# A change to a kernel

A Trainium2 kernel in raw Bass. Each change is traced through the code before it is run; then its result is given, and at the end why.

## The inputs

From the reference program:

~~~python
kernel_name = 'mk_flamingo_gated_d2_seqx_r4_2f59e6'
~~~

The reference program's inputs, by name, type and shape:

~~~text
x: float32 [8, 256, 1024]
ctx_4096: float32 [8, 256, 1024]
g_xattn: float32 [2]
g_ffn: float32 [2]
L0_ffn_g_codes: int32 [2752, 1024]
L0_ffn_g_absmax: float32 [2752, 16]
L0_ffn_g_lora_a: float32 [1024, 16]
L0_ffn_g_lora_b: float32 [16, 2752]
L0_ffn_u_codes: int32 [2752, 1024]
L0_ffn_u_absmax: float32 [2752, 16]
L0_ffn_u_lora_a: float32 [1024, 16]
L0_ffn_u_lora_b: float32 [16, 2752]
L0_ffn_d_codes: int32 [1024, 2752]
L0_ffn_d_absmax: float32 [1024, 43]
L0_ffn_d_lora_a: float32 [2752, 16]
L0_ffn_d_lora_b: float32 [16, 1024]
L1_ffn_W: float32 [1024, 1024]
L1_ffn_lora_A: float32 [32, 1024]
L1_ffn_lora_B: float32 [1024, 32]
L1_ffn_magnitude: float32 [1024]
~~~

## The kernel

This version passes the check below. Parts that the changes do not touch are left out, as marked.

~~~python
from contextlib import ExitStack
import numpy as np
import concourse.bass as bass
# ... lines 4 to 11 stand in the diff
P = 128
B, L, D = 8, 256, 1024
TILES = B * L // P
KD = D // P
BANK = 512
EPS = 1e-5
DFF, R0 = 2752, 16
PAIR = 2 * P
PAIRS = -(-DFF // PAIR)
DFF_PAD = PAIRS * PAIR
QBLK = 64
HEADS0 = 8
ROWS0 = L // HEADS0
TOPK = int(2 * np.log(L))
R1 = 32
HALVES = 2
UNITS = 12
TB = B * L // BANK
# ... lines 30 to 35 stand in the diff
       0.7229568362236023, 1.0]
def nf4_lines():
    out = []
    for j in (4, 5, 6, 7, 0, 1, 2, 3):
        s = NF4[2 * j + 1] - NF4[2 * j]
        o = NF4[2 * j] - 2 * j * s
        out.append((s, o) if j >= 4 else (-s, -o))
    return out
def pack_units():
    units = [(m, c, hf) for c in range(2) for m in (0, 1) for hf in range(2)]
    return units + [(2, c, hf) for c in range(2) for hf in range(2)]
FIRST = 1
def settler(passed):
# ... lines 49 to 58 stand in the diff
        def sb(name, shape, dt=F32):
            return [ctx.enter_context(nc.sbuf_tensor(f"{name}{h}", shape, dt)) for h in range(2)]
        def sem1(name):
            return ctx.enter_context(nc.semaphore(name))
        def sem(name):
            return [sem1(f"{name}{h}") for h in range(2)]
        c_in, eq, ek = sb("c_in", [P, D]), sb("eq", [P, D]), sb("ek", [P, D])
        ekT, cT, rS = sb("ekT", [P, D]), sb("cT", [P, D]), sb("rS", [P, D])
        kvm = sb("kvm", [P, P])
        st, mv, ve, rstd, nmr = sb("st", [P, 12]), sb("mv", [P, 2]), sb("ve", [P, 1]), sb("rstd", [P, 1]), sb("nmr", [P, 1])
        st2, mv2, ve2, rstd2, nmr2 = sb("st2", [P, 12]), sb("mv2", [P, 2]), sb("ve2", [P, 1]), sb("rstd2", [P, 1]), sb("nmr2", [P, 1])
        cm, ncm, ksum, rks = sb("cm", [P, 1]), sb("ncm", [P, 1]), sb("ksum", [P, 1]), sb("rks", [P, 1])
# ... lines 71 to 82 stand in the diff
        stats2_done, mv2_done, ve2_done, rstd2_done, nmr2_done = (sem1(n) for n in ("stats2_done", "mv2_done", "ve2_done", "rstd2_done", "nmr2_done"))
        xn_done, hi_done = sem1("xn_done"), sem1("hi_done")
# ... lines 85 to 103 stand in the diff
                        for h in range(2):
                            pool.wait_ge(mvd, 2 * b + h + 1)
                            settle(pool)
                            pool.tensor_scalar(ve_[h][:], mv_[h][:, 1:2], EPS, None, ALU.add).then_inc(ved, 1)
                            pool.wait_ge(ved, 2 * b + h + 1)
# ... lines 109 to 116 stand in the diff
                        act.wait_ge(out_mm[h], b + FIRST)
                        settle(act)
                        act.activation(eq[h][:], X[:, b * 2 + h, :], ACT.Exp, scale=rstd[h][:], bias=nmr[h][:]).then_inc(eq_done, 1)
                        act.wait_ge(ekT_mm[h], b + FIRST)
                        act.wait_ge(rks_done[h], b + FIRST)
                        act.wait_ge(ncm_done, 2 * b + h + 1)
                        act.activation(ek[h][:], c_in[h][:], ACT.Exp, bias=ncm[h][:], accum_out=ksum[h][:]).then_inc(ek_done, 1)
                    for h in range(2):
                        act.wait_ge(kv_mm[h], b + FIRST)
                        act.wait_ge(cT_mm, 2 * b + h + 1)
                        act.activation(cT[h][:], psT[h][:], ACT.Copy).then_inc(cT_done, 1)
                    for h in range(2):
                        act.wait_ge(xnT_mm[h], b + FIRST)
                        act.wait_ge(nmr2_done, 2 * b + h + 1)
                        settle(act)
                        act.activation(xn[h][:], X[:, b * 2 + h, :], ACT.Identity, scale=rstd2[h][:], bias=nmr2[h][:]).then_inc(xn_done, 1)
# ... lines 133 to 144 stand in the diff
                        pe.wait_ge(ctx_in[h], b * 16 + 16)
                        for k in range(KD):
                            mm = pe.transpose(psT[h][:, k * P:(k + 1) * P], c_in[h][:, k * P:(k + 1) * P], ident[:])
                        mm.then_inc(cT_mm, 1)
                    for h in range(2):
                        pe.wait_ge(t1_done[h], b + FIRST)
                        pe.wait_ge(eq_done, 2 * b + h + 1)
                        for n in range(2):
                            mm = pe.matmul(psS[h][:, n * BANK:(n + 1) * BANK], blk[:], eq[h][:, n * BANK:(n + 1) * BANK], start=True, stop=True)
                        mm.then_inc(sums_done, 1)
                    for h in range(2):
# ... lines 156 to 159 left out
                        mm.then_inc(ekT_mm[h], 1)
                    for h in range(2):
# ... lines 162 to 164 left out
                        mm.then_inc(kv_mm[h], 1)
                    for h in range(2):
# ... lines 167 to 170 left out
                        mm.then_inc(out_mm[h], 1)
                    for h in range(2):
# ... lines 173 to 175 left out
                        mm.then_inc(xnT_mm[h], 1)
            @block.vector
            def _(dve):
                for used in (*rks_done, *lo_done, *t1_done):
                    dve.sem_inc(used, FIRST)
                def stats(b, h, st_, mv_, sd, md):
                    settle(dve)
                    for n in range(2):
                        dve.bn_stats(st_[h][:, 6 * n:6 * n + 6], X[:, b * 2 + h, n * BANK:(n + 1) * BANK]).then_inc(sd, 1)
                    dve.wait_ge(sd, 4 * b + 2 * h + 2)
                    settle(dve)
                    dve.bn_aggr(mv_[h][:], st_[h][:]).then_inc(md, 1)
# ... lines 188 to 194 stand in the diff
                        stats(b, h, st, mv, stats_done, mv_done)
                        dve.wait_ge(ctx_in[h], b * 16 + 16)
                        dve.reduce_max(cm[h][:], c_in[h][:], AX.X).then_inc(cmax_done, 1)
                        dve.wait_ge(cmax_done, 2 * b + h + 1)
                        dve.tensor_scalar(ncm[h][:], cm[h][:], -1.0, None, ALU.mult).then_inc(ncm_done, 1)
                        offset(b, h, mv, rstd, nmr, rstd_done, nmr_done)
                    for h in range(2):
                        dve.wait_ge(ek_done, 2 * b + h + 1)
                        dve.reciprocal(rks[h][:], ksum[h][:]).then_inc(rks_done[h], 1)
                        dve.wait_ge(ekT_mm[h], b + 1 + FIRST)
                        dve.tensor_copy(ekT[h][:], psT[h][:]).then_inc(ekT_done, 1)
                    for h in range(2):
                        dve.wait_ge(sums_done, 2 * b + h + 1)
                        dve.reciprocal(rS[h][:], psS[h][:]).then_inc(rS_done, 1)
                        dve.wait_ge(rks_done[h], b + 1 + FIRST)
                        dve.wait_ge(kv_mm[h], b + 1 + FIRST)
                        dve.scalar_tensor_tensor(kvm[h][:], psT[h][:, 0:P], rks[h][:], blk[:], ALU.mult, ALU.mult).then_inc(kvm_done, 1)
                    for h in range(2):
                        dve.wait_ge(rS_done, 2 * b + h + 1)
                        dve.wait_ge(out_mm[h], b + 1 + FIRST)
                        dve.tensor_tensor(rS[h][:], psS[h][:], rS[h][:], ALU.mult).then_inc(t1_done[h], 1)
                        dve.wait_ge(t1_done[h], b + 1 + FIRST)
                        dve.scalar_tensor_tensor(X[:, b * 2 + h, :], rS[h][:], tg[:, 0:1], X[:, b * 2 + h, :], ALU.mult, ALU.add).then_inc(x_done, 1)
                        dve.wait_ge(x_done, 2 * b + h + 1)
                        stats(b, h, st2, mv2, stats2_done, mv2_done)
# ... lines 220 to 229 stand in the diff
    OPS = 7
    RING = 3
    with ExitStack() as ctx:
        def sb(name, shape, dt=F32):
            return ctx.enter_context(nc.sbuf_tensor(name, shape, dt))
        def sem(name):
            return ctx.enter_context(nc.semaphore(name))
        codes = [sb(f"codes{s}", [P, BANK], I32) for s in range(RING)]
        absm = [sb(f"absm{s}", [P, BANK]) for s in range(RING)]
        line_all = sb("lines", [P, NL, BANK])
        line = [line_all[:, j, :] for j in range(NL)]
        wt = [sb(f"wt{s}", [P, BANK]) for s in range(2)]
# ... lines 242 to 247 left out
        rel = [sb(f"rel{s}", [P, BANK]) for s in range(2)]
        LROWS = 96
        lora_a = sb("lora_a", [LROWS, 3, D], HALF)
        lora_bf = sb("lora_bf", [LROWS, 3, PAIR])
        lora_b = sb("lora_b", [LROWS, 3, PAIR], HALF)
        la_f = line_all[0:LROWS, 0:6, :].rearrange("p (m t) n -> p m (t n)", m=3)
        ps_lora = [ctx.enter_context(nc.psum_tensor(f"ps_lora{s}", [P, BANK], F32)) for s in range(2)]
        ps_ring = [ctx.enter_context(nc.psum_tensor(f"ps_ring{s}", [P, BANK], F32)) for s in range(6)]
        codes_in = [sem(f"codes_in{s}") for s in range(RING)]
        absm_in = [sem(f"absm_in{s}") for s in range(RING)]
        la_in, la_hi, la_done = sem("la_in"), sem("la_hi"), sem("la_done")
        lb_in, lb_hi, lb_done = sem("lb_in"), sem("lb_hi"), sem("lb_done")
        line_done, line_used = sem("line_done"), sem("line_used")
        scaled, wt_done, whi_done, wlo_done = sem("scaled"), sem("wt_done"), sem("whi_done"), sem("wlo_done")
        lora_mm = sem("lora_mm")
        up_mm, rel_done, mul_done, hidhi_done, hidlo_done = (sem(n) for n in ("up_mm", "rel_done", "mul_done", "hidhi_done", "hidlo_done"))
        down_mm, acc_done = sem("down_mm"), sem("acc_done")
# ... lines 265 to 272 left out
        with nc.Block() as block:
            @block.sync
            def _(sp):
                sp.dma_start(la_f, io["lora_a"]).then_inc(la_in, 16)
                def load(j, u, first=False):
                    g = unit_no(j, u)
                    s = u % RING
                    if not first:
                        sp.wait_ge(scaled, g - RING + 1)
                    sp.dma_start(codes[s][:], io["codes"][j, u]).then_inc(codes_in[s], 16)
                    for half in range(2):
                        sp.dma_start(absm[s][half * QBLK:(half + 1) * QBLK, :],
                                     io["absmax"][j, u, half].partition_broadcast(QBLK)).then_inc(absm_in[s], 16)
                def load_lora(j, first=False):
                    if not first:
                        sp.wait_ge(lora_mm, j * UNITS)
                    sp.dma_start(lora_bf[:], io["lora_b"][j]).then_inc(lb_in, 16)
                load_lora(0, first=True)
                for u in range(UNITS):
                    load(0, u, first=u < RING)
                with sp.Fori(1, PAIRS) as j:
                    load_lora(j)
                    for u in range(UNITS):
                        load(j, u)
            @block.scalar
# ... lines 298 to 304 stand in the diff
                    for k, (slope, off) in enumerate(lines_of):
                        if not first:
                            act.wait_ge(line_used, (g - 1) * OPS + (OPS if k in (0, 4) else k if k < 4 else k - 1))
                        act.activation(
                            line[k], codes[u % RING][:], ACT.Copy, bias=off, scale=slope).then_inc(line_done, 1)
                def w_hi(j, u):
                    g = unit_no(j, u)
                    act.wait_ge(wt_done, g + 1)
                    act.activation(dest(u, 0), wt[u % 2][:], ACT.Copy).then_inc(whi_done, 1)
                def relu(j, c, t):
                    n = j * 2 * TB + c * TB + t
                    act.wait_ge(up_mm, n + 1)
                    act.activation(rel[t % 2][:], ps_ring[2 * (t % 2)][:], ACT.Relu).then_inc(rel_done, 1)
                def h_hi(j, c, t):
                    n = j * 2 * TB + c * TB + t
# ... lines 320 to 326 stand in the diff
                    lines(0, u, first=u == 0)
                    if u:
                        w_hi(0, u - 1)
                def pair(j, more):
                    for c in range(2):
                        for t in range(TB):
# ... lines 333 to 343 left out
                            elif more:
                                w_hi(j + 1, t - 1)
                                lines(j + 1, t)
                    if more:
                        for s in range(4):
                            w_hi(j + 1, 3 + s)
                            lines(j + 1, 4 + s)
                with act.Fori(0, PAIRS - 1) as j:
                    pair(j, True)
                pair(PAIRS - 1, False)
            @block.vector
            def _(dve):
# ... lines 356 to 364 stand in the diff
                    for base in (0, 4):
                        for k in range(1, 4):
                            dve.wait_ge(line_done, g * NL + base + k + 1)
# ... lines 368 to 377 left out
                    dve.tensor_tensor(wt[u % 2][:], line[0], line[4], ALU.subtract).then_inc(line_used, 1)
                    n += 1
# ... lines 380 to 389 stand in the diff
                    dve.tensor_tensor(dest(u, 1), wt[u % 2][:], dest(u, 0), ALU.subtract).then_inc(wlo_done, 1)
# ... lines 391 to 397 stand in the diff
                    dve.tensor_tensor(hid_lo[c][:, t * BANK:(t + 1) * BANK], rel[t % 2][:], hid_hi[c][:, t * BANK:(t + 1) * BANK],
                                      ALU.subtract).then_inc(hidlo_done, 1)
                def accumulate(j, n):
# ... lines 401 to 409 stand in the diff
                    if u:
                        w_lo(0, u - 1)
                def pair(j, more):
# ... lines 413 to 428 left out
                    for s in range(4):
                        for n in range(8 * s, 8 * s + 8):
                            if n == 0:
                                dve.wait_ge(acc_done, j * 2 * TILES + FIRST)
# ... lines 433 to 440 left out
            def _(pe):
# ... lines 442 to 522 left out
def phase_autocorrelation(nc, io, res):
    settle = settler(res["passed"])
    X, ident, tg, mhalf = (res[k] for k in ("X", "ident", "tg", "mhalf"))
    CB = BANK
    CH = CB // P
    U = 4
    N = B * 2
    c_d = io["ctx"].rearrange("b (t p) n -> b p t n", p=P)
    with ExitStack() as ctx:
        def sb(name, shape, dt=F32):
            return ctx.enter_context(nc.sbuf_tensor(name, shape, dt))
        def sem(name):
            return ctx.enter_context(nc.semaphore("a_" + name))
        fwd, inv, last = sb("fwd", [P, 2, 3, 2, P]), sb("inv", [P, 5, L]), sb("last", [P, P])
        half_gate = sb("half_gate", [P, 1])
        c_in = [sb(f"a_ctx{s}", [P, 2, D]) for s in range(2)]
# ... lines 539 to 550 left out
        const_in, gate_done = sem("const_in"), sem("gate_done")
        ctx_in = [sem(f"ctx_in{s}") for s in range(2)]
# ... lines 553 to 557 left out
        wT_mm, wT_done, ws_mm, wprod_done, wprod_comb, out_mm, x_done = (sem(n) for n in ("wT_mm", "wT_done", "ws_mm", "wprod_done", "wprod_comb", "out_mm", "x_done"))
        with nc.Block() as block:
            @block.sync
            def _(sp):
                sp.dma_start(fwd[:], io["fwd"]).then_inc(const_in, 16)
                sp.dma_start(inv[:], io["inv"]).then_inc(const_in, 16)
                sp.dma_start(last[:], io["last"]).then_inc(const_in, 16)
                for s in range(2):
                    sp.dma_start(c_in[s][:], c_d[s]).then_inc(ctx_in[s], 16)
                sp.dma_start(res["w1"][:], io["w1"]).then_inc(res["w1_in"], 16)
                with sp.Fori(1, B // 2) as m:
                    for s in range(2):
                        sp.wait_ge(out_mm, 4 * m - 2 + 2 * s + FIRST)
                        sp.dma_start(c_in[s][:], c_d[2 * m + s]).then_inc(ctx_in[s], 16)
            @block.gpsimd
            def _(pool):
                def rstd_of(batch):
                    pool.wait_ge(mv_done, 2 * batch + 2)
                    settle(pool)
                    pool.tensor_scalar(ve[:], mv[:, :, 1], EPS, None, ALU.add).then_inc(ve_done, 1)
                    pool.wait_ge(ve_done, batch + 1)
                    pool.tensor_tensor(rstd[:], ve[:], mhalf[:].to_broadcast([P, 2]), ALU.pow).then_inc(rstd_done, 1)
                def corr_diff(n):
                    pool.wait_ge(prod_done, 4 * n + 4)
                    pool.tensor_tensor(t_ir[:], t_ir[:], t_ri[:], ALU.subtract).then_inc(prod_diff, 1)
                def out_comb(n):
                    for k, (a, b_, op) in enumerate(((e_ri, e_ir, ALU.subtract), (n_rr, n_ii, ALU.add), (n_ri, n_ir, ALU.subtract))):
                        pool.wait_ge(wprod_done, 8 * n + (4, 6, 8)[k] + FIRST)
                        pool.tensor_tensor(a[:], a[:], b_[:], op).then_inc(wprod_comb, 1)
                rstd_of(0)
                corr_diff(0)
                def units(m, more):
                    for r in range(U):
                        n = U * m + r
                        if r % 2 == 0 and (more or r == 0):
                            rstd_of(2 * m + r // 2 + 1)
                        if more or r < U - 1:
                            corr_diff(n + 1)
                        out_comb(n)
                with pool.Fori(0, N // U - 1) as m:
                    units(m, True)
                units(N // U - 1, False)
            @block.scalar
            def _(act):
# ... lines 602 to 624 left out
                def units(m, more):
# ... lines 626 to 639 left out
            def _(pe):
# ... lines 641 to 707 left out
                def units(m, more):
# ... lines 709 to 724 left out
            def _(dve):
# ... lines 726 to 790 left out
                def add(n, m, r):
                    cb = r % 2
                    dve.wait_ge(out_mm, n + 1 + FIRST)
                    for t in range(2):
                        dst = X[:, U * m + 2 * (r // 2) + t, cb * CB:(cb + 1) * CB]
# ... lines 796 to 802 left out
                def units(m, more):
# ... lines 804 to 818 left out
def phase_dora_linear(nc, io, res):
    settle = settler(res["passed"])
    X, ident, tg, mhalf, E, w_in, stored = (res[k] for k in ("X", "ident", "tg", "mhalf", "w1", "w1_in", "stored"))
    out_d = io["out"].rearrange("b (h p) n -> b h p n", p=P)
    with ExitStack() as ctx:
        def sb(name, shape, dt=F32):
            return ctx.enter_context(nc.sbuf_tensor("d_" + name, shape, dt))
        def sb2(name, shape, dt=F32):
            return [sb(f"{name}{h}", shape, dt) for h in range(2)]
        def sem(name):
            return ctx.enter_context(nc.semaphore("d_" + name))
# ... lines 830 to 841 stand in the diff
        lora_mm, E_done, norm_done, rnorm_done, scaled = (sem(n) for n in ("lora_mm", "E_done", "norm_done", "rnorm_done", "scaled"))
        wT_mm, whi_done, wlo_done, gain_done, row_mm, row_done = (sem(n) for n in ("wT_mm", "whi_done", "wlo_done", "gain_done", "row_mm", "row_done"))
        stats_done, mv_done, ve_done, rstd_done, nmr_done, xn_done, hi_done = (
            sem(n) for n in ("stats_done", "mv_done", "ve_done", "rstd_done", "nmr_done", "xn_done", "hi_done"))
        T_mm, lo_done, out_mm, prod_done, x_done = (sem2(n) for n in ("T_mm", "lo_done", "out_mm", "prod_done", "x_done"))
        def following(b, h, steps):
            return b + (h + steps) // 2, (h + steps) % 2
        with nc.Block() as block:
            @block.sync
            def _(sp):
                for dst, name in ((la, "lora1_a"), (lb, "lora1_b"), (mag, "mag")):
                    sp.dma_start(dst[:], io[name]).then_inc(small_in, 16)
                with sp.Fori(0, B) as b:
                    for h in range(2):
                        sp.wait_ge(x_done[h], 2 * b + 2)
                        sp.dma_start(out_d[b, h], X[:, 2 * b + h, :]).then_inc(stored, 16)
                sp.wait_ge(stored, 16 * TILES)
            @block.gpsimd
            def _(pool):
                def rstd_of(b, h):
                    pool.wait_ge(mv_done, 2 * b + h + 1)
                    settle(pool)
                    pool.tensor_scalar(ve[h][:], mv[h][:, 1:2], EPS, None, ALU.add).then_inc(ve_done, 1)
                    pool.wait_ge(ve_done, 2 * b + h + 1)
                    pool.tensor_tensor(rstd[h][:], ve[h][:], mhalf[:], ALU.pow).then_inc(rstd_done, 1)
                for h in range(2):
                    rstd_of(0, h)
                for o in range(KD):
                    pool.wait_ge(norm_done, o + 1)
                    pool.tensor_tensor(rnorm[:, o:o + 1], norm2[:, o:o + 1], mhalf[:], ALU.pow).then_inc(rnorm_done, 1)
                with pool.Fori(1, B) as b:
                    for h in range(2):
                        rstd_of(b, h)
            @block.scalar
            def _(act):
                def normed(b, h):
                    act.wait_ge(T_mm[h], b + FIRST)
                    act.wait_ge(nmr_done, 2 * b + h + 1)
                    settle(act)
                    act.activation(xn[h][:], X[:, 2 * b + h, :], ACT.Identity, scale=rstd[h][:], bias=nmr[h][:]).then_inc(xn_done, 1)
                def high(b, h):
                    act.wait_ge(out_mm[h], 2 * b + FIRST)
                    act.wait_ge(T_mm[h], b + 1 + FIRST)
                    act.activation(x_hi[h][:], psT[h][:], ACT.Copy, scale=LN_SCALE).then_inc(hi_done, 1)
                for h in range(2):
                    normed(0, h)
                for o in range(KD + 1):
                    if o < KD:
                        act.wait_ge(E_done, o + 1)
                        if o:
                            act.wait_ge(norm_done, o)
                        act.activation(sq[:], E[:, o, :], ACT.Square, accum_out=norm2[:, o:o + 1]).then_inc(norm_done, 1)
                    if o >= 1:
                        act.wait_ge(wT_mm, o)
                        act.activation(w_hi[:, :, (o - 1) * P:o * P], psT[(o - 1) % 2][:].rearrange("p (k t) -> p k t", k=KD),
                                       ACT.Copy, scale=W_SCALE).then_inc(whi_done, 1)
                def batch(b, more):
                    for h in range(2):
                        if more or h == 0:
                            high(*following(b, h, 1))
                        if more:
                            normed(*following(b, h, 2))
                high(0, 0)
                with act.Fori(0, B - 1) as b:
                    batch(b, True)
                batch(B - 1, False)
            @block.tensor
            def _(pe):
# ... lines 910 to 961 left out
            def _(dve):
# ... lines 963 to 976 left out
                def add(b, h):
# ... lines 978 to 990 left out
                for o in range(KD + 2):
# ... lines 992 to 997 left out
                    if o >= 2:
                        dve.wait_ge(whi_done, o - 1)
                        cols = slice((o - 2) * P, (o - 1) * P)
                        dve.scalar_tensor_tensor(w_lo[:, :, cols], psT[(o - 2) % 2][:].rearrange("p (k t) -> p k t", k=KD), W_SCALE,
                                                 w_hi[:, :, cols], ALU.mult, ALU.subtract).then_inc(wlo_done, 1)
# ... lines 1003 to 1013 left out
                with dve.Fori(0, B - 1) as b:
                    batch(b, True)
                batch(B - 1, False)
def build(nc, io):
    with ExitStack() as ctx:
        def sb(name, shape, dt=F32):
            return ctx.enter_context(nc.sbuf_tensor(name, shape, dt))
        res = {"X": sb("X", [P, TILES, D]), "ident": sb("ident", [P, P]), "blk": sb("blk", [P, P]),
# ... lines 1022 to 1027 stand in the diff
            phase_linear_attention(nc, io, res)
            phase_nf4_ffn(nc, io, res)
        res["w1"], res["w1_in"] = sb("w1", [P, KD, D]), ctx.enter_context(nc.semaphore("w1_in"))
        phase_autocorrelation(nc, io, res)
        phase_dora_linear(nc, io, res)
def layouts(inputs):
    a = {k: np.asarray(v) for k, v in inputs.items()}
    padf = DFF_PAD - DFF
    kk = KD // 2
# ... lines 1037 to 1046 stand in the diff
    for u, (m, c, hf) in enumerate(units):
        if m < 2:
            cc, ss = gate_up[m]
            codes[:, u] = cc[:, c, :, hf].transpose(0, 3, 2, 1).reshape(PAIRS, P, BANK)
            absmax[:, u] = ss[:, c, :, hf].transpose(0, 3, 2, 1).reshape(PAIRS, 2, BANK)
        else:
            codes[:, u] = dc[hf, :, :, c].transpose(1, 2, 0)
# ... lines 1054 to 1072 stand in the diff
        "x": a["x"], "ctx": a["ctx_4096"], "g_xattn": a["g_xattn"], "g_ffn": a["g_ffn"],
        "ident": np.eye(P, dtype=np.float32), "blk": np.kron(np.eye(P // ROWS0), np.ones((ROWS0, ROWS0))).astype(np.float32),
        "codes": codes, "absmax": absmax, "lora_a": lora_a, "lora_b": lora_b,
    }
    return {k: np.ascontiguousarray(v) for k, v in arrays.items()}
def kernel(**inputs):
# ... lines 1079 to 1081 left out
    arrays, io = {}, {}
    for name, arr in layouts(inputs).items():
        arrays[f"in_{name}"] = arr
        io[name] = nc.dram_tensor(f"in_{name}", arr.shape, mybir.dt.from_np(arr.dtype), kind="ExternalInput").ap()
    io["out"] = nc.dram_tensor("out_0", (B, L, D), F32, kind="ExternalOutput").ap()
# ... lines 1087 to 1089 left out
~~~

## The check

Each version is built for the chip and then run in the instruction-level simulator with its race detector on. The run must end, and the outputs must be finite and agree with the reference within bounds. A version can fail by a data race, a semaphore race, a deadlock, NaN or inf, wrong values, a read of memory that it has not written, or a refusal by the build. The simulator fills memory that was never written with NaN and refuses most reads of bytes that still belong to an earlier tile. The race detector takes semaphore waits and drains, with what follows from them, as order. Queue order serves between TensorE's matmuls and transposes, except in the row-tile case below; on another engine it does not order a compute instruction's write after an earlier compute instruction's read, whatever the distance. It also counts as data races, when nothing orders them, two engines on one PSUM bank and 32-partition quadrant, reads included; two matmuls from different row tiles of one tiling mode into one bank and quadrant; and two Pool instructions in which different Q7 cores both read or both write the same 16 partitions, the cores being counted from each operand's start partition. A wait on an engine's compute instruction covers its earlier compute instructions. Most reads of SBUF or PSUM bytes last written under another tensor's name are refused, padding included.

## Change 1, to the kernel above

~~~diff
--- before.py
+++ after.py
@@ -4,8 +4,7 @@
 from concourse import mybir
 F32 = mybir.dt.float32
 I32 = mybir.dt.int32
-HALF = mybir.dt.bfloat16
-FINE = mybir.dt.float16
+HALF = mybir.dt.float16
 ALU = mybir.AluOpType
 ACT = mybir.ActivationFunctionType
 AX = mybir.AxisListType
@@ -30,6 +29,7 @@
 BIG = 3.0e38
 W_SCALE = 2.0 ** 12
 LN_SCALE = 2.0 ** 6
+WMAX, ABMAX, HMAX = 2.0 ** 13, 2.0 ** 13, 2.0 ** 15
 NF4 = [-1.0, -0.6961928009986877, -0.5250730514526367, -0.39491748809814453, -0.28444138169288635,
        -0.18477343022823334, -0.09105003625154495, 0.0, 0.07958029955625534, 0.16093020141124725,
        0.2461123019456863, 0.33791524171829224, 0.44070982933044434, 0.5626170039176941,
@@ -49,10 +49,109 @@
     def settle(engine):
         engine.sem_inc(passed, 1)
     return settle
+def phase_prepare(nc, io, res):
+    X, ident, blk, tg, mhalf, gates, x_in = (res[k] for k in ("X", "ident", "blk", "tg", "mhalf", "gates", "x_in"))
+    x_d = io["x"].rearrange("b (h p) n -> b h p n", p=P)
+    NQ, NA, NB = io["bound_q"].shape[-1], KD, DFF_PAD // P
+    TINY = 1e-30
+    with ExitStack() as ctx:
+        def sb(name, shape, dt=F32):
+            return ctx.enter_context(nc.sbuf_tensor("p_" + name, shape, dt))
+        def sem(name):
+            return ctx.enter_context(nc.semaphore("p_" + name))
+        q, a, b = sb("q", [P, 3, NQ]), sb("a", [P, 3, NA, R0]), sb("b", [P, 3, NB, R0])
+        a_rows, b_cols = sb("a_rows", [P, 3, NA]), sb("b_cols", [P, 3, NB])
+        own, every, norms = sb("own", [P, 12]), sb("every", [P, 12]), sb("norms", [P, 12])
+        top, diag, ones, half = sb("top", [9, 1]), sb("diag", [9, 9]), sb("ones", [P, P]), sb("half", [P, 1])
+        M, N, rM, rN, ab, rab, abp, ratio, nn = (sb(n, [P, k]) for n, k in (
+            ("M", 3), ("N", 3), ("rM", 3), ("rN", 3), ("ab", 2), ("rab", 2), ("abp", 1), ("ratio", 3), ("nn", 1)))
+        ps_top = ctx.enter_context(nc.psum_tensor("ps_top", [9, P], F32))
+        ps_all = ctx.enter_context(nc.psum_tensor("ps_all", [P, 12], F32))
+        bound_in, const_in, gates_in, const_set = sem("bound_in"), sem("const_in"), sem("gates_in"), sem("const_set")
+        squared, step, top_mm, all_mm, norms_done, tanh_done = (sem(n) for n in ("squared", "step", "top_mm", "all_mm", "norms_done", "tanh_done"))
+        OWN, DIAG, EVERY = 6, 8, 9
+        with nc.Block() as block:
+            @block.sync
+            def _(sp):
+                for dst, name in ((q, "bound_q"), (a, "bound_a"), (b, "bound_b")):
+                    sp.dma_start(dst[:], io[name]).then_inc(bound_in, 16)
+                sp.dma_start(ident[:], io["ident"]).then_inc(const_in, 16)
+                sp.dma_start(blk[:], io["blk"]).then_inc(const_in, 16)
+                for n, g in enumerate(("g_xattn", "g_ffn")):
+                    sp.dma_start(gates[:, 2 * n:2 * n + 2], io[g].partition_broadcast(P)).then_inc(gates_in, 16)
+                for h in range(2):
+                    sp.dma_start(X[:, h, :], x_d[0, h]).then_inc(x_in[h], 16)
+            @block.gpsimd
+            def _(pool):
+                pool.memset(mhalf[:], -0.5).then_inc(const_set, 1)
+                pool.memset(half[:], 0.5).then_inc(const_set, 1)
+                pool.memset(ones[:], 1.0).then_inc(const_set, 1)
+                pool.wait_ge(const_set, 3)
+                pool.wait_ge(step, EVERY)
+                pool.tensor_tensor(norms[:], every[:], half[:].to_broadcast([P, 12]), ALU.pow).then_inc(norms_done, 1)
+            @block.scalar
+            def _(act):
+                act.wait_ge(bound_in, 48)
+                for t in (q, a, b):
+                    act.activation(t[:], t[:], ACT.Square).then_inc(squared, 1)
+                act.wait_ge(gates_in, 32)
+                act.activation(tg[:], gates[:], ACT.Tanh).then_inc(tanh_done, 1)
+            @block.tensor
+            def _(pe):
+                pe.wait_ge(const_in, 32)
+                pe.wait_ge(step, OWN)
+                pe.matmul(ps_top[:], own[:, 0:9], ident[:], start=True, stop=True).then_inc(top_mm, 1)
+                pe.wait_ge(const_set, 3)
+                pe.matmul(ps_all[:, 9:12], ones[:], own[:, 9:12], start=True, stop=True)
+                pe.wait_ge(step, DIAG)
+                pe.matmul(ps_all[:, 0:9], ones[0:9, :], diag[:], start=True, stop=True).then_inc(all_mm, 1)
+            @block.vector
+            def _(dve):
+                dve.wait_ge(squared, 3)
+                dve.reduce_max(own[:, 0:3], q[:], AX.X).then_inc(step, 1)
+                dve.reduce_sum(a_rows[:], a[:], AX.X).then_inc(step, 1)
+                dve.reduce_sum(b_cols[:], b[:], AX.X).then_inc(step, 1)
+                dve.wait_ge(step, 3)
+                dve.reduce_max(own[:, 3:6], a_rows[:], AX.X).then_inc(step, 1)
+                dve.reduce_max(own[:, 6:9], b_cols[:], AX.X).then_inc(step, 1)
+                dve.reduce_sum(own[:, 9:12], a_rows[:], AX.X).then_inc(step, 1)
+                dve.wait_ge(top_mm, 1)
+                dve.reduce_max(top[:], ps_top[:], AX.X).then_inc(step, 1)
+                dve.wait_ge(step, 7)
+                dve.tensor_scalar(diag[:], ident[0:9, 0:9], top[:], None, ALU.mult).then_inc(step, 1)
+                dve.wait_ge(all_mm, 1)
+                dve.tensor_copy(every[:], ps_all[:]).then_inc(step, 1)
+                dve.wait_ge(norms_done, 1)
+                max_q, max_a, max_b, norm_a = (norms[:, 3 * k:3 * k + 3] for k in range(4))
+                dve.tensor_tensor(M[:], max_a, max_b, ALU.mult).then_inc(step, 1)
+                dve.tensor_tensor(N[:], norm_a, max_b, ALU.mult).then_inc(step, 1)
+                dve.reduce_max(ab[:], norms[:, 3:9].rearrange("p (s m) -> p s m", s=2), AX.X).then_inc(step, 1)
+                dve.wait_ge(step, 12)
+                dve.scalar_tensor_tensor(M[:], max_q, TINY, M[:], ALU.max, ALU.add).then_inc(step, 1)
+                dve.tensor_scalar(ratio[:], max_q, D ** 0.5, TINY, ALU.mult, ALU.max).then_inc(step, 1)
+                dve.tensor_scalar(ab[:], ab[:], TINY, None, ALU.max).then_inc(step, 1)
+                dve.wait_ge(step, 15)
+                dve.tensor_tensor(N[:], ratio[:], N[:], ALU.add).then_inc(step, 1)
+                dve.reciprocal(rM[:], M[:]).then_inc(step, 1)
+                dve.reciprocal(rab[:], ab[:]).then_inc(step, 1)
+                dve.tensor_tensor(abp[:], ab[:, 0:1], ab[:, 1:2], ALU.mult).then_inc(step, 1)
+                dve.wait_ge(step, 19)
+                dve.reciprocal(rN[:], N[:]).then_inc(step, 1)
+                dve.tensor_tensor(nn[:], N[:, 0:1], N[:, 1:2], ALU.mult).then_inc(step, 1)
+                dve.tensor_scalar(res["w_scale"][:], rM[:], WMAX, None, ALU.mult).then_inc(step, 1)
+                dve.tensor_scalar(res["ab_scale"][:], rab[:], ABMAX, None, ALU.mult).then_inc(step, 1)
+                dve.wait_ge(step, 23)
+                dve.tensor_scalar(res["lora_gain"][:], res["w_scale"][:], abp[:], ABMAX ** -2, ALU.mult, ALU.mult).then_inc(step, 1)
+                dve.tensor_tensor(ratio[:], M[:], rN[:], ALU.mult).then_inc(step, 1)
+                dve.scalar_tensor_tensor(nn[:], M[:, 2:3], D / (WMAX * HMAX), nn[:], ALU.mult, ALU.mult).then_inc(step, 1)
+                dve.wait_ge(step, 26)
+                dve.scalar_tensor_tensor(res["hid_gain"][:], ratio[:, 0:1], HMAX / (D * WMAX ** 2 * LN_SCALE ** 2), ratio[:, 1:2], ALU.mult, ALU.mult).then_inc(step, 1)
+                dve.wait_ge(tanh_done, 1)
+                dve.tensor_tensor(res["ffn_gain"][:], nn[:], tg[:, 2:3], ALU.mult).then_inc(step, 1)
+                dve.wait_ge(step, 28)
 def phase_linear_attention(nc, io, res):
     settle = settler(res["passed"])
-    X, xT_hi, xT_lo, ident, blk, tg, mhalf, gates = (
-        res[k] for k in ("X", "xT_hi", "xT_lo", "ident", "blk", "tg", "mhalf", "gates"))
+    X, xT_hi, xT_lo, ident, blk, tg, mhalf = (res[k] for k in ("X", "xT_hi", "xT_lo", "ident", "blk", "tg", "mhalf"))
     x_d = io["x"].rearrange("b (h p) n -> b h p n", p=P)
     c_d = io["ctx"].rearrange("b (h p) n -> b h p n", p=P)
     with ExitStack() as ctx:
@@ -71,12 +170,9 @@
         xn = sb("xn", [P, D])
         psS = [ctx.enter_context(nc.psum_tensor(f"psS{h}", [P, D], F32)) for h in range(2)]
         psT = [ctx.enter_context(nc.psum_tensor(f"psT{h}", [P, D], F32)) for h in range(2)]
-        const_in = ctx.enter_context(nc.semaphore("const_in"))
-        gates_in = ctx.enter_context(nc.semaphore("gates_in"))
-        mhalf_set = ctx.enter_context(nc.semaphore("mhalf_set"))
-        tanh_done = ctx.enter_context(nc.semaphore("tanh_done"))
-        x_in, ctx_in, rks_done, ekT_mm, kv_mm, out_mm, t1_done, xnT_mm, lo_done = (
-            sem(n) for n in ("x_in", "ctx_in", "rks_done", "ekT_mm", "kv_mm", "out_mm", "t1_done", "xnT_mm", "lo_done"))
+        x_in = res["x_in"]
+        ctx_in, rks_done, ekT_mm, kv_mm, out_mm, t1_done, xnT_mm, lo_done = (
+            sem(n) for n in ("ctx_in", "rks_done", "ekT_mm", "kv_mm", "out_mm", "t1_done", "xnT_mm", "lo_done"))
         stats_done, mv_done, ve_done, rstd_done, nmr_done = (sem1(n) for n in ("stats_done", "mv_done", "ve_done", "rstd_done", "nmr_done"))
         cmax_done, ncm_done, eq_done, ek_done, sums_done, rS_done = (sem1(n) for n in ("cmax_done", "ncm_done", "eq_done", "ek_done", "sums_done", "rS_done"))
         cT_mm, cT_done, ekT_done, kvm_done, x_done = (sem1(n) for n in ("cT_mm", "cT_done", "ekT_done", "kvm_done", "x_done"))
@@ -85,19 +181,15 @@
         with nc.Block() as block:
             @block.sync
             def _(sp):
-                sp.dma_start(ident[:], io["ident"]).then_inc(const_in, 16)
-                sp.dma_start(blk[:], io["blk"]).then_inc(const_in, 16)
-                for n, g in enumerate(("g_xattn", "g_ffn")):
-                    sp.dma_start(gates[:, 2 * n:2 * n + 2], io[g].partition_broadcast(P)).then_inc(gates_in, 16)
-                with sp.Fori(0, B) as b:
+                for h in range(2):
+                    sp.dma_start(c_in[h][:], c_d[0, h]).then_inc(ctx_in[h], 16)
+                with sp.Fori(1, B) as b:
                     for h in range(2):
                         sp.wait_ge(ekT_mm[h], b + FIRST)
                         sp.dma_start(X[:, b * 2 + h, :], x_d[b, h]).then_inc(x_in[h], 16)
                         sp.dma_start(c_in[h][:], c_d[b, h]).then_inc(ctx_in[h], 16)
             @block.gpsimd
             def _(pool):
-                pool.memset(mhalf[:], -0.5).then_inc(mhalf_set, 1)
-                pool.wait_ge(mhalf_set, 1)
                 with pool.Fori(0, B) as b:
                     for mv_, ve_, rs_, mvd, ved, rsd in ((mv, ve, rstd, mv_done, ve_done, rstd_done),
                                                         (mv2, ve2, rstd2, mv2_done, ve2_done, rstd2_done)):
@@ -109,8 +201,6 @@
                             pool.tensor_tensor(rs_[h][:], ve_[h][:], mhalf[:], ALU.pow).then_inc(rsd, 1)
             @block.scalar
             def _(act):
-                act.wait_ge(gates_in, 32)
-                act.activation(tg[:], gates[:], ACT.Tanh).then_inc(tanh_done, 1)
                 with act.Fori(0, B) as b:
                     for h in range(2):
                         act.wait_ge(nmr_done, 2 * b + h + 1)
@@ -133,12 +223,11 @@
                     for h in range(2):
                         act.wait_ge(xnT_mm[h], b + 1 + FIRST)
                         settle(act)
-                        act.activation(xT_hi[:, :, bass.ds(b * L + h * P, P)], psT[h][:].rearrange("p (k t) -> p k t", k=KD), ACT.Copy).then_inc(hi_done, 1)
+                        act.activation(xT_hi[:, :, bass.ds(b * L + h * P, P)], psT[h][:].rearrange("p (k t) -> p k t", k=KD), ACT.Copy, scale=LN_SCALE).then_inc(hi_done, 1)
             @block.tensor
             def _(pe):
                 for used in (*ekT_mm, *out_mm, *kv_mm, *xnT_mm):
                     pe.sem_inc(used, FIRST)
-                pe.wait_ge(const_in, 32)
                 with pe.Fori(0, B) as b:
                     for h in range(2):
                         pe.wait_ge(lo_done[h], b + FIRST)
@@ -188,7 +277,6 @@
                 def offset(b, h, mv_, rs_, nm_, rsd, nmd):
                     dve.wait_ge(rsd, 2 * b + h + 1)
                     dve.scalar_tensor_tensor(nm_[h][:], mv_[h][:, 0:1], -1.0, rs_[h][:], ALU.mult, ALU.mult).then_inc(nmd, 1)
-                dve.wait_ge(tanh_done, 1)
                 with dve.Fori(0, B) as b:
                     for h in range(2):
                         dve.wait_ge(x_in[h], b * 16 + 16)
@@ -220,10 +308,11 @@
                         offset(b, h, mv2, rstd2, nmr2, rstd2_done, nmr2_done)
                     for h in range(2):
                         dve.wait_ge(hi_done, 2 * b + h + 1)
-                        dve.tensor_tensor(xT_lo[:, :, bass.ds(b * L + h * P, P)], psT[h][:].rearrange("p (k t) -> p k t", k=KD),
-                                          xT_hi[:, :, bass.ds(b * L + h * P, P)], ALU.subtract).then_inc(lo_done[h], 1)
+                        dve.scalar_tensor_tensor(xT_lo[:, :, bass.ds(b * L + h * P, P)], psT[h][:].rearrange("p (k t) -> p k t", k=KD), LN_SCALE,
+                                                 xT_hi[:, :, bass.ds(b * L + h * P, P)], ALU.mult, ALU.subtract).then_inc(lo_done[h], 1)
 def phase_nf4_ffn(nc, io, res):
-    X, xT_hi, xT_lo, tg = (res[k] for k in ("X", "xT_hi", "xT_lo", "tg"))
+    X, xT_hi, xT_lo = (res[k] for k in ("X", "xT_hi", "xT_lo"))
+    w_scale, ab_scale, lora_gain, hid_gain, ffn_gain = (res[k] for k in ("w_scale", "ab_scale", "lora_gain", "hid_gain", "ffn_gain"))
     units = pack_units()
     lines_of = nf4_lines()
     NL = len(lines_of)
@@ -298,7 +387,7 @@
             def _(act):
                 def lora_parts(j):
                     act.wait_ge(lb_in, j * 16 + 16)
-                    act.activation(lora_b[:], lora_bf[:], ACT.Copy).then_inc(lb_hi, 1)
+                    act.activation(lora_b[:], lora_bf[:], ACT.Copy, scale=ab_scale[0:LROWS, 1:2]).then_inc(lb_hi, 1)
                 def lines(j, u, first=False):
                     g = unit_no(j, u)
                     act.wait_ge(codes_in[u % RING], (j * (UNITS // RING) + u // RING) * 16 + 16)
@@ -320,7 +409,7 @@
                     act.wait_ge(mul_done, n + 1)
                     act.activation(hid_hi[c][:, t * BANK:(t + 1) * BANK], rel[t % 2][:], ACT.Copy).then_inc(hidhi_done, 1)
                 act.wait_ge(la_in, 16)
-                act.activation(lora_a[:], la_f, ACT.Copy).then_inc(la_hi, 1)
+                act.activation(lora_a[:], la_f, ACT.Copy, scale=ab_scale[0:LROWS, 0:1]).then_inc(la_hi, 1)
                 act.wait_ge(la_done, 1)
                 lora_parts(0)
                 for u in range(8):
@@ -356,9 +445,10 @@
                 dve.sem_inc(acc_done, FIRST)
                 def lora_parts(j):
                     dve.wait_ge(lb_hi, j + 1)
-                    dve.tensor_tensor(lora_b[64:96], lora_bf[64:96], lora_b[64:96], ALU.subtract).then_inc(lb_done, 1)
+                    dve.scalar_tensor_tensor(lora_b[64:96], lora_bf[64:96], ab_scale[64:96, 1:2], lora_b[64:96], ALU.mult, ALU.subtract).then_inc(lb_done, 1)
                 def weights(j, u):
                     g = unit_no(j, u)
+                    m = units[u][0]
                     n = 0
                     def used():
                         return g * OPS + n
@@ -380,10 +470,10 @@
                     dve.wait_ge(line_used, used())
                     c = j * (UNITS // RING) + u // RING
                     dve.wait_ge(absm_in[u % RING], c * 32 + 32)
-                    dve.tensor_tensor(wt[u % 2][:], wt[u % 2][:], absm[u % RING][:], ALU.mult).then_inc(scaled, 1)
+                    dve.scalar_tensor_tensor(wt[u % 2][:], wt[u % 2][:], w_scale[:, m:m + 1], absm[u % RING][:], ALU.mult, ALU.mult).then_inc(scaled, 1)
                     dve.wait_ge(scaled, g + 1)
                     dve.wait_ge(lora_mm, g + 1)
-                    dve.tensor_tensor(wt[u % 2][:], wt[u % 2][:], ps_lora[u % 2][:], ALU.add).then_inc(wt_done, 1)
+                    dve.scalar_tensor_tensor(wt[u % 2][:], ps_lora[u % 2][:], lora_gain[:, m:m + 1], wt[u % 2][:], ALU.mult, ALU.add).then_inc(wt_done, 1)
                 def w_lo(j, u):
                     g = unit_no(j, u)
                     dve.wait_ge(whi_done, g + 1)
@@ -391,7 +481,7 @@
                 def mul(j, c, t):
                     n = j * 2 * TB + c * TB + t
                     dve.wait_ge(rel_done, n + 1)
-                    dve.tensor_tensor(rel[t % 2][:], rel[t % 2][:], ps_ring[2 * (t % 2) + 1][:], ALU.mult).then_inc(mul_done, 1)
+                    dve.scalar_tensor_tensor(rel[t % 2][:], ps_ring[2 * (t % 2) + 1][:], hid_gain[:], rel[t % 2][:], ALU.mult, ALU.mult).then_inc(mul_done, 1)
                 def h_lo(j, c, t):
                     n = j * 2 * TB + c * TB + t
                     dve.wait_ge(hidhi_done, n + 1)
@@ -401,9 +491,9 @@
                     i, hf = n // HALVES, n % HALVES
                     dve.wait_ge(down_mm, j * 2 * TILES + n + 1)
                     dst = X[:, i, hf * BANK:(hf + 1) * BANK]
-                    dve.scalar_tensor_tensor(dst, ps_ring[n % 6][:], tg[:, 2:3], dst, ALU.mult, ALU.add).then_inc(acc_done, 1)
+                    dve.scalar_tensor_tensor(dst, ps_ring[n % 6][:], ffn_gain[:], dst, ALU.mult, ALU.add).then_inc(acc_done, 1)
                 dve.wait_ge(la_hi, 1)
-                dve.tensor_tensor(lora_a[32:64], la_f[32:64], lora_a[32:64], ALU.subtract).then_inc(la_done, 1)
+                dve.scalar_tensor_tensor(lora_a[32:64], la_f[32:64], ab_scale[32:64, 0:1], lora_a[32:64], ALU.mult, ALU.subtract).then_inc(la_done, 1)
                 lora_parts(0)
                 for u in range(8):
                     weights(0, u)
@@ -830,12 +920,12 @@
         def sem2(name):
             return [sem(f"{name}{h}") for h in range(2)]
         sq = sb("sq", [P, D])
-        w_hi, w_lo = sb("w_hi", [P, KD, D], FINE), sb("w_lo", [P, KD, D], FINE)
+        w_hi, w_lo = sb("w_hi", [P, KD, D], HALF), sb("w_lo", [P, KD, D], HALF)
         la, lb = sb("la", [P, D]), sb("lb", [P, D])
         mag, norm2, rnorm, gain = sb("mag", [P, KD]), sb("norm2", [P, KD]), sb("rnorm", [P, KD]), sb("gain", [P, KD])
         gain_row = sb("gain_row", [P, D])
         st, mv, ve, rstd, nmr = sb2("st", [P, 12]), sb2("mv", [P, 2]), sb2("ve", [P, 1]), sb2("rstd", [P, 1]), sb2("nmr", [P, 1])
-        xn, x_hi, x_lo, prod = sb2("xn", [P, D]), sb2("x_hi", [P, D], FINE), sb2("x_lo", [P, D], FINE), sb2("prod", [P, D])
+        xn, x_hi, x_lo, prod = sb2("xn", [P, D]), sb2("x_hi", [P, D], HALF), sb2("x_lo", [P, D], HALF), sb2("prod", [P, D])
         psT = [ctx.enter_context(nc.psum_tensor(f"d_psT{h}", [P, D], F32)) for h in range(2)]
         psO = [ctx.enter_context(nc.psum_tensor(f"d_psO{h}", [P, D], F32)) for h in range(2)]
         small_in = sem("small_in")
@@ -1022,6 +1112,10 @@
                "tg": sb("tg", [P, 4]), "gates": sb("gates", [P, 4]), "mhalf": sb("mhalf", [P, 1])}
         res["passed"] = ctx.enter_context(nc.semaphore("passed"))
         res["stored"] = ctx.enter_context(nc.semaphore("stored"))
+        res["x_in"] = [ctx.enter_context(nc.semaphore(f"x_in{h}")) for h in range(2)]
+        for name, n in (("w_scale", 3), ("ab_scale", 2), ("lora_gain", 3), ("hid_gain", 1), ("ffn_gain", 1)):
+            res[name] = sb(name, [P, n])
+        phase_prepare(nc, io, res)
         with ExitStack() as inner:
             res["xT_hi"] = inner.enter_context(nc.sbuf_tensor("xT_hi", [P, KD, B * L], HALF))
             res["xT_lo"] = inner.enter_context(nc.sbuf_tensor("xT_lo", [P, KD, B * L], HALF))
@@ -1037,10 +1131,11 @@
     units = pack_units()
     codes = np.zeros((PAIRS, UNITS, P, BANK), np.int32)
     absmax = np.zeros((PAIRS, UNITS, 2, BANK), np.float32)
-    gate_up = []
+    gate_up, absmax_of = [], []
     for m in ("g", "u"):
         c = np.pad(a[f"L0_ffn_{m}_codes"], ((0, padf), (0, 0)))
         s = np.pad(a[f"L0_ffn_{m}_absmax"], ((0, padf), (0, 0)))
+        absmax_of.append(s)
         gate_up.append((c.reshape(PAIRS, 2, P, 2, kk, P), s.reshape(PAIRS, 2, P, 2, kk, 2)))
     dc = np.pad(a["L0_ffn_d_codes"], ((0, 0), (0, padf))).reshape(2, BANK, PAIRS, 2, P)
     ds = np.pad(a["L0_ffn_d_absmax"], ((0, 0), (0, padf // QBLK))).reshape(2, BANK, PAIRS, 2, 2)
@@ -1054,19 +1149,25 @@
             absmax[:, u] = ds[hf, :, :, c].transpose(1, 2, 0)
     lora_a = np.zeros((96, 3, D), np.float32)
     lora_b = np.zeros((PAIRS, 96, 3, PAIR), np.float32)
+    bound_a, bound_b = np.zeros((P, 3, KD, R0), np.float32), np.zeros((P, 3, DFF_PAD // P, R0), np.float32)
     for m, name in enumerate(("g", "u", "d")):
         la, lb = a[f"L0_ffn_{name}_lora_a"], a[f"L0_ffn_{name}_lora_b"]
         wide, long = (la.T, lb) if m < 2 else (lb, la.T)
-        long = np.pad(long, ((0, 0), (0, padf))).reshape(R0, PAIRS, PAIR).transpose(1, 0, 2)
+        long = np.pad(long, ((0, 0), (0, padf)))
+        bound_a[:, m] = wide.T.reshape(KD, P, R0).transpose(1, 0, 2)
+        bound_b[:, m] = long.T.reshape(-1, P, R0).transpose(1, 0, 2)
+        long = long.reshape(R0, PAIRS, PAIR).transpose(1, 0, 2)
         for g in range(3):
             lora_a[32 * g:32 * g + R0, m] = wide
             lora_b[:, 32 * g:32 * g + R0, m] = long
+    bound_q = np.stack([s.reshape(P, -1) for s in (*absmax_of, np.pad(a["L0_ffn_d_absmax"], ((0, 0), (0, padf // QBLK))))], 1)
     fwd, inv = spectra()
     last = np.zeros((P, P), np.float32)
     last[P - 1] = 1.0
     lora1_a, lora1_b = np.zeros((P, D), np.float32), np.zeros((P, D), np.float32)
     lora1_a[:R1], lora1_b[:R1] = a["L1_ffn_lora_A"], a["L1_ffn_lora_B"].T
     arrays = {
+        "bound_q": bound_q, "bound_a": bound_a, "bound_b": bound_b,
         "lora1_a": lora1_a, "lora1_b": lora1_b, "mag": a["L1_ffn_magnitude"].reshape(KD, P).T,
         "w1": a["L1_ffn_W"].reshape(KD, P, D).transpose(1, 0, 2),
         "fwd": fwd, "inv": inv, "last": last,
~~~

### Trace

**1. The diff, hunk by hunk.**
- `HALF` becomes fp16 and `FINE` goes; `WMAX, ABMAX, HMAX` appear.
- New `phase_prepare`: sbuf `p_*`, PSUM `ps_top` [9,128] and `ps_all` [128,12], ten semaphores, chiefly `step`.
- Phase 1 loses the `const_in`, `gates_in`, `mhalf_set` and `tanh_done` waits. Batch 0 of X moves to prepare, batch 0 of `c_in` goes ahead of `Fori(1, B)`, and xT is scaled by `LN_SCALE`.
- FFN: lora parts, weight scaling, `mul` and `accumulate` take pointer scalars from five new `res` tensors.
- Dora: `FINE` becomes `HALF`, which is the same dtype.
- Host: `bound_q`, `bound_a`, `bound_b`.

**2. Host shapes.** DFF_PAD = 11·256 = 2816, padf = 64. Gate and up absmax hold 2816·16 = 45056 values, or 352 per partition. Down holds 1024·44 = 45056, the same. The stack on axis 1 gives [128,3,352] = `q`. `wide.T` is [1024,16], becoming [8,128,16] and then [128,8,16], which fits `a`. `long.T` is [2816,16], becoming 22 blocks, which fits `b` with NB = 22. `long` is then reshaped as before for `lora_b`.

**3. The `step` count.** DVE increments: q max 1, a_rows 2, b_cols 3; wait 3; own columns 4, 5, 6; top 7; wait 7; diag 8; every 9. Then M 10, N 11, ab 12; wait 12; M 13, ratio 14, ab 15; wait 15; N 16, rM 17, rab 18, abp 19; wait 19; rN 20, nn 21, w_scale 22, ab_scale 23; wait 23; lora_gain 24, ratio 25, nn 26; wait 26; hid_gain 27, ffn_gain 28; wait 28. OWN = 6, DIAG = 8 and EVERY = 9 agree, and one engine makes every increment. No wait is short, so no deadlock arises: PE needs 6, DVE needs `top_mm`, PE needs 8, DVE needs `all_mm`, Pool needs 9, DVE needs `norms_done`.

**4. Same-engine hazards on DVE.** The Trainium skill's VectorE page says the pipeline flush does not make a read after write safe, so each pair needs a wait.
- `ratio` written at 14 is read at 16, across wait 15. It is rewritten at 25, after wait 19 has covered that read.
- `N` written at 11 is read and rewritten at 16, and read by 20 and 21 after wait 19.
- `w_scale` 22 and `abp` 19 feed 24 after wait 23.
- `nn` 21 feeds 26 after wait 23, and 26 feeds 28 after wait 26.
- `M` 13 is read at 17, 25 and 26, all beyond wait 15.

No unordered pair remains.

**5. Cross-engine reads in prepare.** ACT squares q, a and b after `bound_in` 48; DVE waits `squared` 3. DVE reads `ident[0:9, 0:9]` without a `const_in` wait of its own. Its `top_mm` wait follows PE's `pe.wait_ge(const_in, 32)`, so the order is carried. Pool reads `half` after `const_set` 3, and `ones` is covered on PE by the same value. `ffn_gain` reads tg after `tanh_done`.

**6. PE operands.** `own[:, 0:9]` by `ident` gives [9,128], matching `ps_top`. `ones[0:9, :]` by `diag` [9,9] gives [128,9], every partition getting the nine maxima. `ones` by `own[:, 9:12]` gives sums over partitions. The second `start=True` in `ps_all`'s bank clears bits, not data, by the skill's PSUM page. Columns 9:12 are complete and receive no further matmul, so they survive. The row extents are 128 and 9, which are not two row tiles of one mode. DVE copies only after `all_mm`.

**7. Do `ps_top` and `ps_all` share a bank?** After `top_mm`, DVE runs `dve.reduce_max(top[:], ps_top[:], AX.X)` while PE, needing only `const_set` 3, may write `ps_all[:, 9:12]`. Nothing orders the two. `ps_top` is 512 bytes per partition and `ps_all` is 48. If the allocator packs them, both lie in bank 0, quadrant 0, and a race follows; if each tensor takes its own bank, none does. The printed lines do not show the rounding of a raw PSUM allocation. The other printed PSUM tensors all fill whole banks and settle nothing. The Trainium skill does not say. This stays a residual risk and not a finding.

**8. Handover to phase 1.** Prepare's own buffers are finished when DVE passes `step` 28: the bound DMAs were waited for by ACT, ident and blk by PE, gates by ACT. Only the two X loads may be in flight. X and `x_in` live in the outer context, and DVE's wait at b = 0 is `x_in[h]` ≥ 16. At b = 1 SP waits `ekT_mm[h]` ≥ 2, meaning batch 0's transpose is done; the wait for value 32 follows. The last trip, b = 7, waits 8 and reaches 128. `c_in` gets 16 before the loop, then 32 at b = 1. The old trip-0 wait was already met by the initial `FIRST`, so nothing is lost.

**9. Removed waits.** `mhalf`, tg, ident and blk are all written in prepare, and its engines waited for them before the Block ended. The names are unchanged, so no read of another tensor's bytes arises.

**10. Pointer scalars in the FFN.** `ab_scale[64:96, 1:2]` with `lora_bf[64:96]` and `lora_b[64:96]` all start in quadrant 2; the `la_f` version sits in quadrant 1. ACT Copy takes `scale=ab_scale[0:LROWS, ...]`, a per-partition fp32 pointer, which the ScalarE page provides for. `mul` has one PSUM tensor, as do `wt_done`'s add and `accumulate`. The scales are fp32 and written across 128 partitions. The semaphore pattern around each replaced instruction is unchanged.

**11. Scaling algebra.** ps_lora carries ABMAX²/(ab0·ab1). `lora_gain` = w_scale·abp·ABMAX⁻² turns that into w_scale. Weights are bounded by M, so the fp16 value stays at or below 8192. Gate and up carry 64·WMAX/M each. `hid_gain` = M0·M1·HMAX/(N0·N1·D·WMAX²·64²) leaves true·HMAX/(D·N0·N1). With a normalised row of length at most 32 and a weight norm at most N, the hidden magnitude is at most 32768, below 65504. Down multiplies by WMAX/M2, and `ffn_gain` = M2·D·N0·N1·tg/(WMAX·HMAX) undoes both.

**12. fp16 range elsewhere.** xT is at most 32·64 = 2048. The hi/lo split has LN_SCALE on both sides: the Copy scale and the `scalar_tensor_tensor` multiply. Lora parts are at most 8192. Hidden values far below the bound keep an absolute error of about fp16's smallest step on the lo part, which is harmless. TINY guards every reciprocal in prepare. No overflow or zero divide appears. Whether omitted autocorrelation lines use `HALF` is not visible.

**13. Space.** The persistent growth is ten floats per partition. Prepare adds roughly 12 KiB beside X alone. The FFN total cannot be formed, since lines are left out.

**14. Weighing.** Counts, algebra, quadrants and handovers close. The riskiest new access is the DVE read of `ps_top` beside the matmul into `ps_all[:, 9:12]`. Only their being separate PSUM tensors in separate banks closes it. The riskiest moved load, X batch 0, is closed by `dve.wait_ge(x_in[h], b * 16 + 16)`. The forecast is a pass, with a bank race as the main alternative.

Verdict before the run: it passes the check (chance of passing: 76 in 100).

### Result

The version passed the check.

## Why change 1 passed

A near version failed with a semaphore race:

~~~text
SemaphoreRace: DVE (I-453) waits for semaphore $102 x_in0 >= 16, which can be met by SP (I-76) (incremented it to 16) and also by SP (I-76) (incremented it to 128): on hardware the wait may pass after either.
~~~

From that version to this one:

~~~diff
--- before.py
+++ after.py
@@ -80,7 +80,6 @@
                 for n, g in enumerate(("g_xattn", "g_ffn")):
                     sp.dma_start(gates[:, 2 * n:2 * n + 2], io[g].partition_broadcast(P)).then_inc(gates_in, 16)
-                with sp.Fori(0, B) as i:
-                    for h in range(2):
-                        sp.dma_start(X[:, i * 2 + h, :], x_d[i, h]).then_inc(x_in[h], 16)
+                for h in range(2):
+                    sp.dma_start(X[:, h, :], x_d[0, h]).then_inc(x_in[h], 16)
             @block.gpsimd
             def _(pool):
@@ -154,4 +153,5 @@
     settle = settler(res["passed"])
     X, xT_hi, xT_lo, ident, blk, tg, mhalf = (res[k] for k in ("X", "xT_hi", "xT_lo", "ident", "blk", "tg", "mhalf"))
+    x_d = io["x"].rearrange("b (h p) n -> b h p n", p=P)
     c_d = io["ctx"].rearrange("b (h p) n -> b h p n", p=P)
     with ExitStack() as ctx:
@@ -182,7 +182,10 @@
             @block.sync
             def _(sp):
-                with sp.Fori(0, B) as b:
+                for h in range(2):
+                    sp.dma_start(c_in[h][:], c_d[0, h]).then_inc(ctx_in[h], 16)
+                with sp.Fori(1, B) as b:
                     for h in range(2):
                         sp.wait_ge(ekT_mm[h], b + FIRST)
+                        sp.dma_start(X[:, b * 2 + h, :], x_d[b, h]).then_inc(x_in[h], 16)
                         sp.dma_start(c_in[h][:], c_d[b, h]).then_inc(ctx_in[h], 16)
             @block.gpsimd
~~~

The place that could most easily have broken is the sharing of `x_in[h]` by two phases. The near version issued all eight loads per half in prepare's `sp.Fori(0, B)` with no wait between them, sixteen for both halves. The message says DVE's wait for `x_in0 >= 16` could be met by the increment to 16 and also by the same instruction's increment to 128.

Here prepare issues only batch 0. Later X loads follow `sp.wait_ge(ekT_mm[h], b + FIRST)`. With `FIRST` = 1, b = 1 needs 2, which PE reaches only after batch 0's ek transposes. Those read `ek`, so they must follow `ek_done`; PE's wait for it is among the left-out lines. ACT's ek instruction waits for `ncm_done`, which DVE increments behind its wait `x_in[h]` ≥ 16. So the load that makes 32 is issued only after the wait for 16 has passed. At b = 7 the gate is 8, and the last load makes 128.

The deciding rule is in the message, and the Trainium skill's DMA page agrees: with two DMAs in flight on one semaphore, the later one's early engine completions can fill the count.

On a chip. No chip run of this version is shown, and a pass in the simulator leaves that open.

The trace in hindsight. The forecast was right. Step 8 decided it, with the gate at 2 for b = 1 and 8 for b = 7, though it never said that the gate also keeps the increments of `x_in` apart; step 14 credits only the DVE wait. Step 13 is false in "beside X alone": `ident`, `blk`, `tg`, `gates` and `mhalf` are allocated there too. Step 7 left the bank placement of `ps_top` and `ps_all` open, as the printed lines do not show it; the pass settles that the detector saw no conflict in this build. Steps 12 and 13 rest partly on left-out lines.

To carry over. When a load moves to an earlier phase but keeps its semaphore, check that each later increment is ordered after the consumer's wait for the previous value, or after the increments that this wait counts, and name the chain from that wait or those increments to the gate before the next load.
